# A change to a kernel

A Trainium2 kernel in Tile. Each change is traced through the code before it is run; then its result is given, and at the end why.

## The inputs

From the reference program:

~~~python
kernel_name = 'mk_adj_preln_d2_adj_512_650f68'
~~~

The reference program's inputs, by name, type and shape:

~~~text
x: float32 [2708, 512]
adj: float32 [2708, 2708]
L0_gnn_W: float32 [8, 512, 64]
L0_gnn_b: float32 [8, 64]
L0_gnn_a_self: float32 [8, 64]
L0_gnn_a_neigh: float32 [8, 64]
L1_gnn_W1: float32 [512, 64]
L1_gnn_W2: float32 [64, 64]
L1_gnn_W3: float32 [512, 64]
L1_gnn_U1: float32 [2, 512, 512]
L1_gnn_U2: float32 [2, 512, 512]
L1_gnn_U3: float32 [2, 512, 512]
L1_gnn_gamma: float32 [512]
L1_gnn_beta: float32 [512]
~~~

## The kernel

This version passes the check below. Parts that the changes do not touch are left out, as marked.

~~~python
import math
from contextlib import ExitStack
import concourse.bass as bass
import concourse.tile as tile
from concourse import mybir
from concourse.masks import make_identity
from concourse._compat import with_exitstack
# ... lines 8 to 13 stand in the diff
AX = mybir.AxisListType
PSUM = bass.MemoryType.PSUM
DRAM = bass.MemoryType.DRAM
PE = mybir.EngineType.PE
ACT = mybir.EngineType.Activation
DVE = mybir.EngineType.DVE
SP = mybir.EngineType.SP
P = 128
LEAKY_ALPHA = 0.2
LN_EPS = 1e-5
P_NUC = 0.9
X_LO = math.exp(-4.0)
# ... lines 26 to 35 stand in the diff
    tc: tile.TileContext,
    x: bass.AP,
    adj: bass.AP,
    adj_t: bass.AP,
    w_gat: bass.AP,
    b_gat: bass.AP,
    a_self: bass.AP,
    a_neigh: bass.AP,
    w1: bass.AP,
    w2: bass.AP,
# ... lines 46 to 52 left out
):
    nc = tc.nc
    N, D = x.shape
    H, _, DH = w_gat.shape
    DA = w1.shape[1]
    STEPS = u1.shape[0]
    assert D == H * DH == 512 and STEPS == 2 and DA == 64
    KD = D // P
    NT = -(-N // P)
    rows = [min(P, N - i * P) for i in range(NT)]
    cols = [slice(i * P, i * P + rows[i]) for i in range(NT)]
    NFULL = N // P
    NCH = -(-N // 512)
    CW = -(-(-(-N // NCH)) // 4) * 4
    chunks = [(c, min(c + CW, N)) for c in range(0, N, CW)]
    TG = 4
    tgroups = [list(range(g, min(g + TG, NT))) for g in range(0, NT, TG)]
    G = 2
    pairs = [list(range(g, min(g + G, NT))) for g in range(0, NT, G)]
    quads = [list(range(g, min(g + 2 * G, NT))) for g in range(0, NT, 2 * G)]
    dram = ctx.enter_context(tc.tile_pool(name="dram", bufs=1, space=DRAM))
    const = ctx.enter_context(tc.tile_pool(name="const", bufs=1))
    x1_d = dram.tile([N, D], F32, name="x1_d")
    y_d = dram.tile([N, D], F32, name="y_d")
    kq_d = dram.tile([P, N], F32, name="kq_d")
# ... lines 78 to 81 left out
    xfb_d = dram.tile([2, N, D], F32, name="xfb_d")
    xa_d = dram.tile([N, D], F32, name="xa_d")
    en_d = dram.tile([H, N], F32, name="en_d")
    ident = const.tile([P, P], F32, name="ident")
    make_identity(nc, ident)
    ident_b = const.tile([P, P], BF16, name="ident_b")
    nc.vector.tensor_copy(ident_b, ident)
    q_t = [const.tile([P, P], F32, name=f"q_t{i}") for i in range(2 * G)]
    for q in q_t:
        nc.gpsimd.memset(q, 0.0)
    nhalf = const.tile([P, 1], F32, name="nhalf")
    nc.vector.memset(nhalf, -0.5)
    rsum = const.tile([P, NT], F32, name="rsum")
    csum = const.tile([P, NT], F32, name="csum")
    rinv = const.tile([P, NT], F32, name="rinv")
    cinv = const.tile([P, NT], F32, name="cinv")
# ... lines 98 to 104 stand in the diff
        nc.vector.bn_stats(st[:pr], src)
# ... lines 106 to 112 stand in the diff
            nc.tensor.transpose(pt[:, k, :pr], src[:pr, k * P:(k + 1) * P], ident[:pr, :pr])
        dst = pool.tile([P, KD, P], F32, name=name)
        nc.scalar.copy(dst[:, :, :pr], pt[:, :, :pr])
        return dst
    C = 1.0 - LEAKY_ALPHA
    DV = DH + 1
    HG = 4
    hgroups = [list(range(g, min(g + HG, H))) for g in range(0, H, HG)]
    nchunks = [(c, min(c + 512, N)) for c in range(0, N, 512)]
    with ExitStack() as l0:
        big = l0.enter_context(tc.tile_pool(name="l0", bufs=1))
# ... lines 124 to 131 left out
        with tc.tile_pool(name="l0w", bufs=1) as wp, tc.tile_pool(name="l0p", bufs=2) as pp, \
                tc.tile_pool(name="l0ps", bufs=2, space=PSUM) as ps:
# ... lines 134 to 140 left out
            for i, vec in enumerate((a_self, a_neigh)):
                v_b = pp.tile([P, D], F32, name="v_b")
                nc.sync.dma_start(out=v_b, in_=row_bcast(vec, D))
                for k in range(KD):
                    prod = pp.tile([P, D], F32, name="prod")
                    nc.vector.tensor_mul(prod, w_sb[:, k, :], v_b)
                    nc.vector.tensor_reduce(wa[:, k, i * H:(i + 1) * H],
                                            prod.rearrange("p (h d) -> p h d", h=H),
                                            axis=AX.X, op=OP.add)
            hs = wp.tile([P, KD, NT], F32, name="hs")
            r_t = wp.tile([H, N], F32, name="r_t")
            for t in range(NT):
                pr = rows[t]
                xt = pp.tile([P, D], F32, name="xt", bufs=3)
                nc.sync.dma_start(out=xt[:pr], in_=x[cols[t], :])
                h = pp.tile([P, D], F32, name="h")
                layernorm(pp, xt[:pr], h[:pr], pr)
# ... lines 158 to 162 left out
                for k in range(KD):
                    nc.scalar.activation(h_t[:, k, :pr], pt[:, k, :pr], AF.Copy,
                                         accum_out=hs[:, k, t:t + 1])
# ... lines 166 to 177 left out
                nc.scalar.activation(fw[:pr, t, :, DH], pe[:pr], AF.Exp)
                nc.scalar.activation(kk[:pr, t, :], pe[:pr], AF.Exp, scale=-C)
                nc.scalar.activation(r_t[:, cols[t]], pr_t[:, :pr], AF.Exp, scale=C)
                nc.vector.tensor_mul(fw[:pr, t, :, :DH],
                                     pf[:pr].rearrange("p (h d) -> p h d", h=H),
                                     fw[:pr, t, :, DH:].to_broadcast([pr, H, DH]))
            nc.sync.dma_start(out=en_d, in_=r_t)
            hsum = wp.tile([P, KD], F32, name="hsum")
            nc.vector.tensor_reduce(hsum, hs, axis=AX.X, op=OP.add)
            psum_f = ps.tile([P, D], F32, name="pf")
            for k in range(KD):
                hsum_b = pp.tile([P, P], F32, name="hsum_b")
                nc.vector.tensor_copy(hsum_b, hsum[:, k:k + 1].to_broadcast([P, P]))
# ... lines 191 to 193 left out
        adjp = l0.enter_context(tc.tile_pool(name="l0adj", bufs=2))
        rbp = l0.enter_context(tc.tile_pool(name="l0r", bufs=2))
        tp = l0.enter_context(tc.tile_pool(name="l0t", bufs=10))
        work = l0.enter_context(tc.tile_pool(name="l0work", bufs=2))
        small = l0.enter_context(tc.tile_pool(name="l0small", bufs=3))
        ps_o = l0.enter_context(tc.tile_pool(name="l0pso", bufs=6, space=PSUM))
        ps_t = l0.enter_context(tc.tile_pool(name="l0pst", bufs=1, space=PSUM))
# ... lines 201 to 207 left out
        for ci, (n0, n1) in enumerate(nchunks):
            cw = n1 - n0
            tiles = [t for t in range(NT) if n0 <= t * P < n1]
# ... lines 211 to 215 left out
            for t in range(NT):
                pr = rows[t]
                a_c.append(adjp.tile([P, 512], F32, name="a_c", bufs=NT + 2))
                nc.sync.dma_start(out=a_c[t][:pr, :cw], in_=adj_t[cols[t], n0:n1])
                s_c = small.tile([P, 512], BF16, name="s_c", bufs=4)
                wide = min(512, NT * P - n0)
                if pr < P or cw < wide:
                    nc.gpsimd.memset(s_c, 0.0)
                nc.scalar.activation(s_c[:pr, :cw], a_c[t][:pr, :cw], AF.Copy,
                                     accum_out=cpart[:pr, t, ci:ci + 1])
# ... lines 226 to 228 left out
                nc.sync.dma_start(out=s_d[t * P:(t + 1) * P, n0:n0 + wide], in_=s_c[:, :wide])
            for t in tiles:
                row_sums(t)
            o_t = work.tile([DV, H, 512], F32, name="o_t", bufs=1)
            for grp in hgroups:
                po = [ps_o.tile([DV, 512], F32, name="po") for _ in grp]
                for t in range(NT):
                    pr = rows[t]
                    for i, hd in enumerate(grp):
                        e = tp.tile([P, 512], F32, name="e")
                        nc.vector.scalar_tensor_tensor(e[:pr, :cw], r_b[:pr, hd, :cw], kk[:pr, t, hd:hd + 1],
                                                       a_c[t][:pr, :cw], op0=OP.max, op1=OP.mult)
                        nc.tensor.matmul(po[i][:, :cw], lhsT=fw[:pr, t, hd, :], rhs=e[:pr, :cw],
                                         start=(t == 0), stop=(t == NT - 1))
                for i, hd in enumerate(grp):
                    nc.scalar.copy(o_t[:, hd, :cw], po[i][:, :cw])
            for t in tiles:
                pr = rows[t]
# ... lines 247 to 251 left out
                den = small.tile([P, H], F32, name="den")
                pos = []
                for g, grp in enumerate(hgroups):
                    pn = ps_t.tile([P, HG, DV], F32, name=f"pn{g}")
                    for i, hd in enumerate(grp):
                        nc.tensor.transpose(pn[:pr, i, :], o_t[:, hd, c0:c0 + pr], ident[:DV, :DV])
                    nc.vector.tensor_scalar(den[:pr, grp[0]:grp[-1] + 1], pn[:pr, :, DH],
                                            lone_n[:pr, t:t + 1], None, op0=OP.add)
                    pos.append(pn)
                rden = small.tile([P, H], F32, name="rden")
                nc.vector.reciprocal(rden[:pr], den[:pr])
                for pn, grp in zip(pos, hgroups):
                    s = slice(grp[0], grp[-1] + 1)
                    nc.vector.scalar_tensor_tensor(
                        o3[:pr, s, :], fsum.rearrange("p (h d) -> p h d", h=H)[:pr, s, :],
                        lone[:pr, t:t + 1], pn[:pr, :, :DH], op0=OP.mult, op1=OP.add)
                nc.gpsimd.tensor_mul(o3[:pr], o3[:pr], rden[:pr].unsqueeze(2).to_broadcast([pr, H, DH]))
                nc.gpsimd.tensor_add(o[:pr], o[:pr], b_b[:pr])
                nc.vector.scalar_tensor_tensor(o[:pr], o[:pr], 0.0, xt[:pr], op0=OP.max, op1=OP.add)
                nc.gpsimd.dma_start(out=x1_d[cols[t], :], in_=o[:pr])
        if NFULL:
            nc.vector.tensor_reduce(csum[:, :NFULL], cpart[:, :NFULL, :], axis=AX.X, op=OP.add)
        if NFULL < NT:
            nc.vector.tensor_reduce(csum[:rows[-1], NFULL:], cpart[:rows[-1], NFULL:, :], axis=AX.X, op=OP.add)
    for r, c0, c1 in [(P, 0, NFULL), (rows[-1], NFULL, NT)]:
        if c0 == c1:
            continue
        s = (slice(0, r), slice(c0, c1))
        for v, inv in ((rsum, rinv), (csum, cinv)):
            nc.vector.tensor_scalar(v[s], v[s], 1.0, 1e-12, op0=OP.add, op1=OP.max)
            nc.vector.reciprocal(inv[s], v[s])
        nc.vector.tensor_mul(ratio[s], cinv[s], rsum[s])
    kw = const.tile([P, KD, 2 * DA], F32, name="kw")
    with tc.tile_pool(name="w12", bufs=1) as wp, tc.tile_pool(name="w12ps", bufs=1, space=PSUM) as ps:
        nc.sync.dma_start(out=kw[:, :, :DA], in_=w3.rearrange("(k p) a -> p k a", p=P))
# ... lines 287 to 297 left out
            nc.tensor.matmul(pw[:, k], lhsT=w1_t[:, k], rhs=w2_sb, start=True, stop=True)
        nc.scalar.copy(kw[:, :, DA:], pw)
    def project(psum, v_t, t, dst):
        pr = rows[t]
        pk = psum.tile([P, KD, P], F32, name="t")
        for k in range(KD):
            nc.tensor.matmul(pk[:, 0, :pr], lhsT=kw[:, k, :], rhs=v_t[:, k, :pr],
                             start=(k == 0), stop=(k == KD - 1))
        nc.scalar.copy(dst, pk[:, 0, :pr])
# ... lines 307 to 325 stand in the diff
                nc.scalar.copy(q_t[t % (2 * G)][:DA, :rows[t]], self.kq_s[DA:2 * DA, cols[t]])
        def products(self):
            wide, small, ps_l = self.pools
            for t in self.grp:
                pr = rows[t]
                p = wide.tile([P, N], F32, name="p", bufs=4)
                for c0, c1 in chunks:
                    pl = ps_l.tile([P, 512], F32, name="t")
                    nc.tensor.matmul(pl[:pr, :c1 - c0], lhsT=q_t[t % (2 * G)][:, :pr], rhs=self.kq_s[:, c0:c1],
# ... lines 335 to 464 stand in the diff
            v.reciprocal(fr, cut)
            v.tensor_mul(over, over, fr)
            for i, pr in tiles:
                v.tensor_scalar(junk_b[:pr], ps_[i][:pr], cut[:pr, i:i + 1], None, op0=OP.is_equal)
                v.tensor_tensor_scan(ps_[i][:pr], junk_b[:pr], junk_b[:pr], 0.0, OP.add, OP.bypass)
                v.scalar_tensor_tensor(fr[:pr, i:i + 1], ps_[i][:pr, N - 1:N], 1.0, over[:pr, i:i + 1],
                                       op0=OP.add, op1=OP.subtract)
                v.scalar_tensor_tensor(junk_b[:pr], ps_[i][:pr], fr[:pr, i:i + 1], junk_b[:pr],
                                       op0=OP.is_ge, op1=OP.mult)
                v.scalar_tensor_tensor(keep[i][:pr], junk_b[:pr], 0.0, keep[i][:pr],
                                       op0=OP.is_equal, op1=OP.mult, accum_out=den[:pr, i:i + 1])
        def bisect():
            v.memset(ends[:, 0, 0], X_LO)
            v.memset(ends[:, 1, 0], X_HI)
            for _ in range(BISECT_STEPS):
                v.tensor_add(cur[:, 0], ends[:, 0, 0], ends[:, 1, 0])
                v.tensor_scalar(cur[:, 0], cur[:, 0], 0.5, None, op0=OP.mult)
                v.tensor_mul(th, cur[:, 0], cur[:, 0])
                v.tensor_mul(th, th, th)
                for i, pr in tiles:
                    v.scalar_tensor_tensor(junk_b[:pr], ps_[i][:pr], th[:pr, i:i + 1], ps_[i][:pr],
                                           op0=OP.is_ge, op1=OP.mult, accum_out=cur[:pr, 2, i:i + 1])
                v.tensor_tensor(side[:, 0], cur[:, 2], thr, op=OP.is_ge)
                v.tensor_tensor(side[:, 1], cur[:, 2], thr, op=OP.is_lt)
                v.copy_predicated(ends[:, 0, 0], side[:, 0], cur[:, 0])
                v.copy_predicated(ends[:, 1, 0], side[:, 1], cur[:, 0])
            v.tensor_mul(d, ends[:, :, 0], ends[:, :, 0])
            v.tensor_mul(d, d, d)
            half = junk.shape[1]
            for i, pr in tiles:
                v.scalar_tensor_tensor(keep[i][:pr], ps_[i][:pr], d[:pr, 1, i:i + 1], ps_[i][:pr],
                                       op0=OP.is_ge, op1=OP.mult, accum_out=over[:pr, i:i + 1])
                v.scalar_tensor_tensor(ps_[i][:pr], ps_[i][:pr], d[:pr, 0, i:i + 1], ps_[i][:pr],
                                       op0=OP.is_ge, op1=OP.mult)
                v.tensor_tensor(ps_[i][:pr], ps_[i][:pr], keep[i][:pr], op=OP.subtract)
                for c0 in range(0, N, half):
                    w = min(half, N - c0)
                    within = ps_[i][:pr, c0:c0 + w]
                    v.tensor_tensor_scan(junk[:pr, :w], within, within, over[:pr, i:i + 1], OP.add, OP.bypass)
                    v.tensor_copy(over[:pr, i:i + 1], junk[:pr, w - 1:w])
                    v.tensor_tensor(junk[:pr, :w], junk[:pr, :w], within, op=OP.subtract)
                    v.scalar_tensor_tensor(within, junk[:pr, :w], thr[:pr, i:i + 1], within,
# ... lines 507 to 534 stand in the diff
            what = what[0] | what[1] | what[2] | what[3]
# ... lines 536 to 551 stand in the diff
        big = pool.tile([P, D], F32, name="split_b")
        low = pool.tile([P, D], F32, name="split_l")
        nc.scalar.mul(big[:pr], x, 4097.0)
        eng.tensor_tensor(low[:pr], big[:pr], x, op=OP.subtract)
        eng.tensor_tensor(dst[:pr, 0], big[:pr], low[:pr], op=OP.subtract)
        nc.gpsimd.tensor_tensor(dst[:pr, 1], x, dst[:pr, 0].bitcast(F32), op=OP.subtract)
    def split_rows(pool, eng, x, t, to):
        hl = pool.tile([P, 2, D], F32R, name="split_hl")
        if rows[t] < P:
            nc.gpsimd.memset(hl.bitcast(F32), 0.0)
        split(pool, eng, x, hl, rows[t])
        nc.gpsimd.dma_start(out=to[t * P:(t + 1) * P], in_=hl.bitcast(F32))
    for s in range(STEPS):
        last = s == STEPS - 1
        with ExitStack() as st:
            big = st.enter_context(tc.tile_pool(name=f"s{s}big", bufs=1))
            wide = st.enter_context(tc.tile_pool(name=f"s{s}wide", bufs=2))
            sp = st.enter_context(tc.tile_pool(name=f"s{s}sp", bufs=4 if last else 3))
            work = st.enter_context(tc.tile_pool(name=f"s{s}work", bufs=2))
            up = st.enter_context(tc.tile_pool(name=f"s{s}u", bufs=4))
            parts = None if last else st.enter_context(tc.tile_pool(name=f"s{s}parts", bufs=1))
            small = st.enter_context(tc.tile_pool(name=f"s{s}small", bufs=2))
            ps_t = st.enter_context(tc.tile_pool(name=f"s{s}pst", bufs=2, space=PSUM))
            ps_a = st.enter_context(tc.tile_pool(name=f"s{s}psa", bufs=2, space=PSUM))
            ps_s = st.enter_context(tc.tile_pool(name=f"s{s}pss", bufs=1, space=PSUM))
            va = big.tile([P, NT, D], F32, name="va")
            kq_s = big.tile([P, N], F32, name="kq")
            if not last:
                for t in range(NT):
                    pr = rows[t]
                    x1 = work.tile([P, D], F32, name="xw", bufs=2)
                    nc.sync.dma_start(out=x1[:pr], in_=x1_d[cols[t], :])
                    layernorm(small, x1[:pr], va[:pr, t, :], pr)
# ... lines 585 to 588 left out
            else:
                h = (NT - NT % G - G) * P
                for c in (slice(0, h), slice(h, N)):
                    nc.sync.dma_start(out=kq_s[:, c], in_=kq_d[:, c])
                for t in range(NT):
                    nc.sync.dma_start(out=va[:rows[t], t, :], in_=xa_d[cols[t], :])
# ... lines 595 to 598 left out
            def part(half, b):
# ... lines 600 to 604 left out
                if last or first:
                    half[:] = [ps_s.tile([P, D], F32, name=f"q{i}") for i in range(len(quad))]
                hl_d = (fhl_d if first else bhl_d) if last else vhl_d
                cs = range(NT) if last else range(0, NT // 2) if first else range(NT // 2, NT)
                steps = []
                def product(c):
                    hl = sp.tile([P, 2, D], F32R, name="hl")
                    nc.sync.dma_start(out=hl.bitcast(F32), in_=hl_d[c * P:(c + 1) * P])
                    s_b = sp.tile([P, 2 * G * P], BF16, name="s_b", bufs=3)
                    nc.sync.dma_start(out=s_b[:, :w], in_=s_d[c * P:(c + 1) * P, quad[0] * P:quad[0] * P + w])
                    s_r = sp.tile([P, 2 * G * P], F32R, name="s_r", bufs=3 if last else 2)
                    nc.gpsimd.tensor_copy(s_r[:, :w], s_b[:, :w])
                    for j in range(len(quad)):
                        for h in range(2):
                            nc.tensor.matmul(half[j], lhsT=s_r[:, j * P:(j + 1) * P], rhs=hl[:, h],
                                             start=(c == 0 and h == 0), stop=(c == NT - 1 and h == 1))
                def scaled(t, ps, i, inv, to):
                    pr = rows[t]
                    x = work.tile([P, D], F32, name="xe")
                    nc.scalar.activation(x[:pr], ps[:pr], AF.Copy, scale=inv[:pr, t:t + 1])
                    nc.gpsimd.dma_start(out=xfb_d[i, cols[t], :], in_=x[:pr])
                    if not last:
                        split_rows(parts, nc.gpsimd, x[:pr], t, to)
                steps += [lambda c=c: product(c) for c in cs]
                if last or not first:
                    for j, t in enumerate(quad):
                        if first or not last:
                            steps.append(lambda j=j, t=t: scaled(t, half[j], 0, rinv, fhl_d))
                        if not first:
                            steps.append(lambda j=j, t=t: scaled(t, half[j], 1, cinv, bhl_d))
                return steps
            def diffused(grp):
                out_ = []
                for i in range(2):
                    for t in grp:
                        x = work.tile([P, D], F32, name=f"x{i}")
                        nc.sync.dma_start(out=x[:rows[t]], in_=xfb_d[i, cols[t], :])
                        out_.append(x)
                return out_[:len(grp)], out_[len(grp):]
            def attended(grp, keep, rden, fills, others, then):
                def turned(i, t, cs):
                    pr = rows[t]
                    pt = ps_t.tile([P, TG, P], F32, name="t")
                    at = work.tile([P, TG, P], F32, name="at")
                    for j, c in enumerate(cs):
                        nc.tensor.transpose(pt[:rows[c], j, :pr], keep[i][:pr, cols[c]], ident[:pr, :pr])
                    full = sum(rows[c] == P for c in cs)
                    for r, j0, j1 in ((P, 0, full), (rows[cs[-1]], full, len(cs))):
                        if j0 < j1:
                            nc.scalar.copy(at[:r, j0:j1, :pr], pt[:r, j0:j1, :pr])
                    return at
                steps = [(i, t, cs) for i, t in enumerate(grp) for cs in tgroups]
                at = turned(*steps[0])
                xa = []
                total = len(others)
# ... lines 660 to 667 stand in the diff
                        nc.tensor.matmul(pa[:pr], lhsT=at[:rows[c], j, :pr], rhs=va[:rows[c], c, :],
                                         start=(c == 0), stop=(c == NT - 1))
                    while others and len(others) * len(steps) > total * (len(steps) - 1 - n):
                        others.pop(0)()
                    if cs[-1] == NT - 1:
                        xa.append(work.tile([P, D], F32, name="xa"))
                        nc.scalar.activation(xa[i][:pr], pa[:pr], AF.Copy, scale=rden[:pr, i:i + 1])
                        if not last:
                            nc.gpsimd.dma_start(out=xa_d[cols[t], :], in_=xa[i][:pr])
                    at = nxt
                return xa, at
            def turned_rows(grp, v):
                return [transposed(up, ps_t, v[i], rows[t], "v_t") for i, t in enumerate(grp)]
            def mixed(grp, v_t, xb, xa):
                pz = [ps_a.tile([P, D], F32, name="a") for _ in grp]
                for n, u in enumerate((u1, u2, u3)):
                    nxt = turned_rows(grp, (xb, xa)[n]) if n < 2 else None
                    for k in range(KD):
                        u_k = up.tile([P, D], F32, name="u_k", bufs=4 if last else 3)
                        nc.sync.dma_start(out=u_k, in_=u[s, k * P:(k + 1) * P, :])
                        for i, t in enumerate(grp):
                            nc.tensor.matmul(pz[i][:rows[t]], lhsT=v_t[i][:, k, :rows[t]], rhs=u_k,
                                             start=(n == 0 and k == 0), stop=(n == 2 and k == KD - 1))
                    if n == 2 and not last:
                        for i, t in enumerate(grp):
                            kq = small.tile([P, P], F32, name="kq_t", bufs=1)
                            project(ps_t, v_t[i], t, kq[:, :rows[t]])
                            nc.gpsimd.dma_start(out=kq_d[:, cols[t]], in_=kq[:, :rows[t]])
                    v_t = nxt
                out_ = []
                for i, t in enumerate(grp):
                    pr = rows[t]
                    y = work.tile([P, D], F32, name="yo")
                    nc.scalar.copy(y[:pr], pz[i][:pr])
                    z = work.tile([P, D], F32, name="xw", bufs=2) if last else va[:, t, :]
                    if last:
                        nc.sync.dma_start(out=z[:pr], in_=y_d[cols[t], :])
                    nc.gpsimd.tensor_tensor(y[:pr], y[:pr], z[:pr], op=OP.add)
                    if not last:
                        nc.gpsimd.dma_start(out=y_d[cols[t], :], in_=y[:pr])
# ... lines 708 to 717 stand in the diff
                nc.gpsimd.dma_start(out=out[cols[t], :], in_=y[:pr])
            pools = (wide, small, ps_t)
            NP = len(pairs)
            with tc.manual_schedule(engines={PE, ACT, DVE, SP}):
# ... lines 722 to 728 stand in the diff
                lg[1].queries()
                for step in part(half, 0):
                    step()
                done = []
                ready = None
                for g in range(-1, NP):
                    fills = []
                    if g + 2 < NP:
                        lg[g + 2].products()
# ... lines 738 to 751 stand in the diff
                            xf, xb = diffused(pairs[g])
                            xa, v_t = attended(pairs[g], keep, rden, fills, others, lambda: turned_rows(pairs[g], xf))
                        for step in others:
                            step()
                        if g >= 0:
                            done.extend(mixed(pairs[g], v_t, xb, xa))
# ... lines 758 to 769 stand in the diff
_OUTS = [((2708, 512), 'float32')]
def kernel(**inputs):
    import numpy as _np
    import concourse.bacc as _bacc
    import concourse.tile as _tile
    from concourse import mybir as _mybir
    from concourse.bass_utils import run_bass_kernel_spmd as _run
    nc = _bacc.Bacc("TRN2", target_bir_lowering=False, num_devices=1)
    arrays, args = {}, []
    for name in _INS:
# ... lines 780 to 782 left out
        args.append(nc.dram_tensor(f"in_{name}_dram", a.shape, _mybir.dt.from_np(a.dtype), kind="ExternalInput").ap())
    for i, (shape, dtype) in enumerate(_OUTS):
        dt = _mybir.dt.from_np(_np.dtype(dtype))
        args.append(nc.dram_tensor(f"out_{i}_dram", shape, dt, kind="ExternalOutput").ap())
    with _tile.TileContext(nc) as tc:
        kernel_body(tc, *args)
# ... lines 789 to 791 left out
~~~

## The check

Each version is built for the chip and then run in the instruction-level simulator with its race detector on. The run must end, and the outputs must be finite and agree with the reference within bounds. A version can fail by a data race, a semaphore race, a deadlock, NaN or inf, wrong values, a read of memory that it has not written, or a refusal by the build. The simulator fills memory that was never written with NaN and refuses most reads of bytes that still belong to an earlier tile. Tile gives a tile its slot at its first write; tiles of one tag take their slots in the order in which the code first writes them, while other ready work may be reordered; a deadlock over slots is found when the kernel is built.

## Change 1, to the kernel above

~~~diff
--- before.py
+++ after.py
@@ -8,6 +8,7 @@
 F32 = mybir.dt.float32
 BF16 = mybir.dt.bfloat16
 I32 = mybir.dt.int32
+U8 = mybir.dt.uint8
 F32R = mybir.dt.float32r
 AF = mybir.ActivationFunctionType
 OP = mybir.AluOpType
@@ -26,10 +27,13 @@
 X_HI = 1.003
 BISECT_STEPS = 28
 GUESS = ((0.715, -0.82, 0.4), (0.711, -0.798, 0.392))
+ABOUT = (0.9, 1.0, 1.1)
 CURVE = 0.4
-AIM = 4.0
 CAP = 0.06
-EVALS = (4, 7)
+AIM = (4.0, 8.0)
+ROUNDS = (2, 4)
+MORE_ROUNDS = 3
+NEXT = (8, 16)
 @with_exitstack
 def kernel_body(
     ctx: ExitStack,
@@ -98,7 +102,7 @@
     ratio = const.tile([P, NT], F32, name="ratio")
     def row_bcast(ap, n):
         return bass.AP(tensor=ap.tensor, offset=ap.offset, ap=[[0, P], [1, n]])
-    def layernorm(pool, src, dst, pr):
+    def layernorm(pool, src, dst, pr, later=False):
         st = pool.tile([P, 6], F32, name="ln_st")
         mv = pool.tile([P, 2], F32, name="ln_mv")
         rs = pool.tile([P, 1], F32, name="ln_rs")
@@ -106,7 +110,11 @@
         nc.vector.bn_aggr(mv[:pr], st[:pr])
         nc.gpsimd.tensor_scalar(rs[:pr], mv[:pr, 1:2], LN_EPS, None, op0=OP.add)
         nc.gpsimd.tensor_tensor(rs[:pr], rs[:pr], nhalf[:pr], OP.pow)
-        nc.vector.tensor_scalar(dst, src, mv[:pr, 0:1], rs[:pr], op0=OP.subtract, op1=OP.mult)
+        def scale():
+            nc.vector.tensor_scalar(dst, src, mv[:pr, 0:1], rs[:pr], op0=OP.subtract, op1=OP.mult)
+        if later:
+            return scale
+        scale()
     def transposed(pool, psum, src, pr, name):
         pt = psum.tile([P, KD, P], F32, name="t")
         for k in range(KD):
@@ -307,19 +315,27 @@
     sides = const.tile([P, 2, G], F32, name="sides")
     nc.vector.memset(sides[:, 0], 0.0)
     nc.vector.memset(sides[:, 1], 1.0)
-    guess = const.tile([P, STEPS], F32, name="guess")
+    powers = const.tile([P, STEPS, 2, G], F32, name="powers")
     for s in range(STEPS):
-        nc.vector.memset(guess[:, s:s + 1], GUESS[s][2])
+        for i in range(2):
+            nc.vector.memset(powers[:, s, i], GUESS[s][i])
+    NA = len(ABOUT)
     class Logits:
         def __init__(self, pools, s, grp, kq_s):
             self.pools, self.s, self.grp, self.kq_s = pools, s, grp, kq_s
             _, small, _ = pools
             self.tot = small.tile([P, G], F32, name="tot")
-            self.half = small.tile([P, 2, G], F32, name="half")
-            self.x0 = small.tile([P, G], F32, name="x0")
-            if any(rows[t] < P for t in grp) or len(grp) < G:
-                nc.gpsimd.memset(self.tot, 1.0)
-                nc.gpsimd.memset(self.half, 1.0)
+            self.half = small.tile([P, G], F32, name="half")
+            self.pts = small.tile([P, NA, 3, G], F32, name="pts")
+            self.th = small.tile([P, NA, G], F32, name="th_a")
+            self.thr, self.top, self.cap = (small.tile([P, G], F32, name=n) for n in ("thr", "top", "cap"))
+            self.nth = small.tile([P, NA, G], F32, name="nth", bufs=1)
+            self.above = small.tile([P, NA, G], F32, name="above", bufs=1)
+            self.signs = small.tile([P, NA, G], F32, name="signs", bufs=1)
+            self.ragged = any(rows[t] < P for t in grp) or len(grp) < G
+            if self.ragged:
+                for x in (self.tot, self.half, self.above, self.signs, self.pts):
+                    nc.gpsimd.memset(x, 1.0)
             self.p = []
         def queries(self):
             for t in self.grp:
@@ -335,130 +351,155 @@
                                      start=True, stop=True)
                     nc.scalar.copy(p[:pr, c0:c1], pl[:pr, :c1 - c0])
                 self.p.append(p)
-        def exp(self):
+        def exp(self, looks=True):
             _, small, _ = self.pools
+            gp = nc.gpsimd
             nmx = small.tile([P, 2, G], F32, name="nmx1")
             for i, t in enumerate(self.grp):
                 pr = rows[t]
                 nc.vector.tensor_reduce(nmx[:pr, 0, i:i + 1], self.p[i][:pr], axis=AX.X, op=OP.max, negate=True)
-            def root(i, pr, p, j):
-                if j == 0:
-                    nc.scalar.mul(nmx[:pr, 1, i:i + 1], nmx[:pr, 0, i:i + 1], 0.5)
-                w = slice(0, N // 2) if j == 0 else slice(N // 2, N)
-                junk = small.tile([P, N // 2], BF16, name="junk_h", bufs=1)
-                nc.scalar.activation(junk[:pr, :w.stop - w.start], p[:pr, w], AF.Exp, scale=0.5,
-                                     bias=nmx[:pr, 1, i:i + 1], accum_out=self.half[:pr, j, i:i + 1])
-            def full(i, pr, p):
-                nc.scalar.activation(p[:pr], p[:pr], AF.Exp, bias=nmx[:pr, 0, i:i + 1],
+            def over(i, func, **kw):
+                pr = rows[self.grp[i]]
+                junk = small.tile([P, N], U8, name="junk_a", bufs=1)
+                nc.scalar.activation(junk[:pr], self.p[i][:pr], func, **kw)
+            def root(i, pr):
+                nc.scalar.mul(nmx[:pr, 1, i:i + 1], nmx[:pr, 0, i:i + 1], 0.5)
+                over(i, AF.Exp, scale=0.5, bias=nmx[:pr, 1, i:i + 1], accum_out=self.half[:pr, i:i + 1])
+            def full(i, pr):
+                nc.scalar.activation(self.p[i][:pr], self.p[i][:pr], AF.Exp, bias=nmx[:pr, 0, i:i + 1],
                                      accum_out=self.tot[:pr, i:i + 1])
-            def guess_x():
-                lt = small.tile([P, G], F32, name="lt")
-                lh = small.tile([P, G], F32, name="lh")
-                ga, gb, _ = GUESS[self.s]
-                nc.gpsimd.tensor_tensor(self.half[:, 0], self.half[:, 0], self.half[:, 1], op=OP.add)
-                nc.scalar.activation(lt, self.tot, AF.Ln)
-                nc.scalar.activation(lh, self.half[:, 0], AF.Ln)
-                nc.scalar.mul(lt, lt, ga)
-                for i in range(G):
-                    nc.scalar.activation(lh[:, i:i + 1], lh[:, i:i + 1], AF.Identity, scale=gb, bias=lt[:, i:i + 1])
-                nc.scalar.activation(self.x0, lh, AF.Exp, bias=guess[:, self.s:self.s + 1])
+            def points():
+                x0 = small.tile([P, 2, G], F32, name="x0")
+                gp.tensor_tensor(x0[:, 0], self.tot, powers[:, self.s, 0], op=OP.pow)
+                gp.tensor_tensor(x0[:, 1], self.half, powers[:, self.s, 1], op=OP.pow)
+                gp.tensor_tensor(x0[:, 0], x0[:, 0], x0[:, 1], op=OP.mult)
+                gp.tensor_scalar(x0[:, 0], x0[:, 0], math.exp(GUESS[self.s][2]), X_LO * 1.5, op0=OP.mult, op1=OP.max)
+                for j, m in enumerate(ABOUT):
+                    gp.tensor_scalar(self.pts[:, j, 0], x0[:, 0], m, 0.9995, op0=OP.mult, op1=OP.min)
+                gp.tensor_tensor(self.th, self.pts[:, :, 0], self.pts[:, :, 0], op=OP.mult)
+                gp.tensor_tensor(self.th, self.th, self.th, op=OP.mult)
+                gp.tensor_scalar(self.nth, self.th, -1.0, None, op0=OP.mult)
+                gp.tensor_scalar(self.thr, self.tot, P_NUC, None, op0=OP.mult)
+                gp.tensor_scalar(self.top, self.tot, 1.0 + CURVE, None, op0=OP.mult)
+                gp.tensor_scalar(self.cap, self.tot, CAP, None, op0=OP.mult)
+            def masses():
+                gp.tensor_scalar(self.signs, self.signs, 0.5, 0.5 * N, op0=OP.mult, op1=OP.add)
+                gp.tensor_tensor(self.signs, self.signs, self.th, op=OP.mult)
+                gp.tensor_tensor(self.pts[:, :, 2], self.signs, self.above, op=OP.add)
             steps = []
             for i, t in enumerate(self.grp):
-                args = (i, rows[t], self.p[i])
-                steps += [lambda a=args: root(*a, 0), lambda a=args: root(*a, 1), lambda a=args: full(*a)]
-            return steps + [guess_x]
-    def search(lg, evals, early, late):
-        (wide, small, _), grp, ps_, tot, x0 = lg.pools, lg.grp, lg.p, lg.tot, lg.x0
+                steps += [lambda a=(i, rows[t]): root(*a), lambda a=(i, rows[t]): full(*a)]
+            steps.append(points)
+            if looks:
+                for i, t in enumerate(self.grp):
+                    for j in range(NA):
+                        for func, to in ((AF.Relu, self.above), (AF.Sign, self.signs)):
+                            def look(i=i, j=j, pr=rows[t], func=func, to=to):
+                                over(i, func, bias=self.nth[:pr, j, i:i + 1], accum_out=to[:pr, j, i:i + 1])
+                            steps.append(look)
+                steps.append(masses)
+            return steps
+    def search(lg, looked, early, late):
+        (wide, small, _), grp, ps_, tot, thr, s = lg.pools, lg.grp, lg.p, lg.tot, lg.thr, lg.s
         v = nc.vector
+        nx = NEXT[s]
         tiles = [(i, rows[t]) for i, t in enumerate(grp)]
-        ragged = any(pr < P for _, pr in tiles) or len(tiles) < G
         junk = wide.tile([P, -(-N // 4) * 2], F32, name="junk", bufs=1)
         junk_b = junk.bitcast(BF16)[:, :N]
         keep = [wide.tile([P, N], F32, name="keep") for _ in tiles]
         def vec(name, *shape, dtype=F32):
-            return small.tile([P, *shape, G], dtype, name=name)
-        thr = vec("thr")
-        v.tensor_scalar(thr, tot, P_NUC, None, op0=OP.mult)
+            return small.tile([P, *shape, G], dtype, name=name, bufs=1)
         ends = vec("ends", 2, 3)
         cur = vec("cur", 3)
         th = vec("th")
         g0 = vec("g0")
-        top = vec("top")
-        if ragged:
+        if lg.ragged:
             v.memset(cur, 0.0)
-        v.tensor_scalar(cur[:, 0], x0, X_LO * 1.5, 0.99, op0=OP.max, op1=OP.min)
-        v.tensor_mul(th, cur[:, 0], cur[:, 0])
-        v.tensor_mul(th, th, th)
-        v.tensor_scalar(top, tot, 1.0 + CURVE, None, op0=OP.mult)
-        cap = vec("cap")
-        v.tensor_scalar(cap, tot, CAP, None, op0=OP.mult)
-        def aim(dst):
-            v.scalar_tensor_tensor(dst, th, AIM, cap, op0=OP.mult, op1=OP.min)
+        def aim(dst, th):
+            v.scalar_tensor_tensor(dst, th, AIM[s], lg.cap, op0=OP.mult, op1=OP.min)
             v.scalar_tensor_tensor(dst, tot, 1.0 - P_NUC + CURVE, dst, op0=OP.mult, op1=OP.add)
             v.reciprocal(dst, dst)
-        aim(g0)
+        def mass(i, pr, th, dst):
+            v.scalar_tensor_tensor(junk_b[:pr], ps_[i][:pr], th, ps_[i][:pr],
+                                   op0=OP.is_ge, op1=OP.mult, accum_out=dst)
+        if not looked:
+            for j in range(NA):
+                for i, pr in tiles:
+                    mass(i, pr, lg.th[:pr, j, i:i + 1], lg.pts[:pr, j, 2, i:i + 1])
+        aim(g0, lg.th[:, NA // 2])
         v.tensor_scalar(ends[:, 0, 1], tot, CURVE, None, op0=OP.mult)
-        v.tensor_copy(ends[:, 1, 1], top)
+        v.tensor_copy(ends[:, 1, 1], lg.top)
         v.reciprocal(ends[:, :, 1], ends[:, :, 1])
         v.tensor_tensor(ends[:, :, 1], ends[:, :, 1], g0.unsqueeze(1).to_broadcast([P, 2, G]), op=OP.subtract)
         v.memset(ends[:, 0, 0], X_LO)
         v.memset(ends[:, 1, 0], X_HI)
         v.tensor_copy(ends[:, 0, 2], tot)
         v.memset(ends[:, 1, 2], 0.0)
+        pg = lg.pts[:, :, 1]
+        v.tensor_tensor(pg, lg.top.unsqueeze(1).to_broadcast([P, NA, G]), lg.pts[:, :, 2], op=OP.subtract)
+        v.reciprocal(pg, pg)
+        v.tensor_tensor(pg, pg, g0.unsqueeze(1).to_broadcast([P, NA, G]), op=OP.subtract)
+        below = vec("below", 2, NA, dtype=I32)
+        for e, order, op in ((0, range(NA), OP.is_ge), (1, reversed(range(NA)), OP.is_lt)):
+            v.tensor_scalar(below[:, e], pg, 0.0, None, op0=op)
+            for j in order:
+                v.copy_predicated(ends[:, e], below[:, e, j].unsqueeze(1).to_broadcast([P, 3, G]), lg.pts[:, j])
         side = vec("side", 2, dtype=I32)
         d = vec("d", 2)
         fr = vec("fr")
-        for it in range(evals):
-            if it == 2 and evals > 4:
-                v.tensor_copy(fr, g0)
-                aim(g0)
-                v.tensor_tensor(fr, fr, g0, op=OP.subtract)
-                v.tensor_tensor(ends[:, :, 1], ends[:, :, 1], fr.unsqueeze(1).to_broadcast([P, 2, G]), op=OP.add)
-            for i, pr in tiles:
-                v.scalar_tensor_tensor(junk_b[:pr], ps_[i][:pr], th[:pr, i:i + 1], ps_[i][:pr],
-                                       op0=OP.is_ge, op1=OP.mult, accum_out=cur[:pr, 2, i:i + 1])
-            v.tensor_tensor(fr, top, cur[:, 2], op=OP.subtract)
-            v.reciprocal(fr, fr)
-            v.tensor_tensor(cur[:, 1], fr, g0, op=OP.subtract)
-            v.scalar_tensor_tensor(side, cur[:, 1].unsqueeze(1).to_broadcast([P, 2, G]), 0.0, sides,
-                                   op0=OP.is_ge, op1=OP.not_equal)
-            v.copy_predicated(ends, side.unsqueeze(2).to_broadcast([P, 2, 3, G]),
-                              cur.unsqueeze(1).to_broadcast([P, 2, 3, G]))
-            if it == 1:
-                early()
-            if it == evals - 1:
-                break
-            v.tensor_tensor(d, ends[:, 1, 0:2], ends[:, 0, 0:2], op=OP.subtract)
-            if evals > 4:
+        def rounds(n, aim_at=()):
+            for it in range(n):
+                v.tensor_tensor(d, ends[:, 1, 0:2], ends[:, 0, 0:2], op=OP.subtract)
                 v.tensor_scalar(d[:, 1], d[:, 1], -1e-12, None, op0=OP.min)
-            v.reciprocal(fr, d[:, 1])
-            v.tensor_mul(fr, fr, ends[:, 0, 1])
-            v.tensor_scalar(fr, fr, -0.95, -0.05, op0=OP.max, op1=OP.min)
-            v.tensor_mul(fr, fr, d[:, 0])
-            v.tensor_tensor(cur[:, 0], ends[:, 0, 0], fr, op=OP.subtract)
-            v.tensor_mul(th, cur[:, 0], cur[:, 0])
+                v.reciprocal(fr, d[:, 1])
+                v.tensor_mul(fr, fr, ends[:, 0, 1])
+                v.tensor_scalar(fr, fr, -0.95, -0.05, op0=OP.max, op1=OP.min)
+                v.tensor_mul(fr, fr, d[:, 0])
+                v.tensor_tensor(cur[:, 0], ends[:, 0, 0], fr, op=OP.subtract)
+                v.tensor_mul(th, cur[:, 0], cur[:, 0])
+                v.tensor_mul(th, th, th)
+                if it in aim_at:
+                    v.tensor_copy(fr, g0)
+                    aim(g0, th)
+                    v.tensor_tensor(fr, fr, g0, op=OP.subtract)
+                    v.tensor_tensor(ends[:, :, 1], ends[:, :, 1], fr.unsqueeze(1).to_broadcast([P, 2, G]), op=OP.add)
+                for i, pr in tiles:
+                    mass(i, pr, th[:pr, i:i + 1], cur[:pr, 2, i:i + 1])
+                v.tensor_tensor(fr, lg.top, cur[:, 2], op=OP.subtract)
+                v.reciprocal(fr, fr)
+                v.tensor_tensor(cur[:, 1], fr, g0, op=OP.subtract)
+                v.scalar_tensor_tensor(side, cur[:, 1].unsqueeze(1).to_broadcast([P, 2, G]), 0.0, sides,
+                                       op0=OP.is_ge, op1=OP.not_equal)
+                v.copy_predicated(ends, side.unsqueeze(2).to_broadcast([P, 2, 3, G]),
+                                  cur.unsqueeze(1).to_broadcast([P, 2, 3, G]))
+                if it == 0 and aim_at is not None and not begun:
+                    begun.append(early())
+        begun = []
+        rounds(ROUNDS[s], (0,) if s else ())
+        low = vec("low", dtype=I32)
+        short = vec("short", dtype=I32)
+        kept = vec("kept", 2)
+        def choose():
+            v.tensor_tensor(low, ends[:, 0, 2], thr, op=OP.is_lt)
+            v.tensor_copy(kept[:, 0], ends[:, 1, 0])
+            v.tensor_copy(kept[:, 1], ends[:, 1, 2])
+            v.copy_predicated(kept[:, 0], low, ends[:, 0, 0])
+            v.copy_predicated(kept[:, 1], low, ends[:, 0, 2])
+            v.tensor_mul(th, kept[:, 0], kept[:, 0])
             v.tensor_mul(th, th, th)
-        low = vec("low", dtype=I32)
-        kept = vec("kept", 2)
-        v.tensor_tensor(low, ends[:, 0, 2], thr, op=OP.is_lt)
-        v.tensor_copy(kept[:, 0], ends[:, 1, 0])
-        v.tensor_copy(kept[:, 1], ends[:, 1, 2])
-        v.copy_predicated(kept[:, 0], low, ends[:, 0, 0])
-        v.copy_predicated(kept[:, 1], low, ends[:, 0, 2])
-        v.tensor_mul(th, kept[:, 0], kept[:, 0])
-        v.tensor_mul(th, th, th)
-        mass = kept[:, 1]
-        v8 = small.tile([P, G, 8], F32, name="v8")
-        s8 = small.tile([P, G, 8], F32, name="s8")
+        choose()
+        vn = small.tile([P, G, nx], F32, name="vn", bufs=1)
+        sn = small.tile([P, G, nx], F32, name="sn", bufs=1)
         cut = vec("cut")
-        den = vec("den1")
+        den = small.tile([P, G], F32, name="den1")
         over = vec("over")
-        flag = small.tile([P, 32], F32, name="flag")
-        flag_t = small.tile([P, 32], F32, name="flag_t")
-        flag_i = small.tile([P, 1], I32, name="flag_i")
-        if ragged:
-            v.memset(v8, 1.0)
-            v.memset(s8, 1.0)
+        tied = vec("tied")
+        flag = small.tile([P, 32], F32, name="flag", bufs=1)
+        flag_t = small.tile([P, 32], F32, name="flag_t", bufs=1)
+        flag_i = small.tile([P, 4], I32, name="flag_i", bufs=1)
+        if lg.ragged:
+            v.memset(vn, 1.0)
+            v.memset(sn, 1.0)
             v.memset(den, 1.0)
         def ties():
             v.tensor_tensor(over, den, thr, op=OP.subtract)
@@ -507,28 +548,39 @@
                                            op0=OP.is_lt, op1=OP.mult)
                 v.scalar_tensor_tensor(keep[i][:pr], keep[i][:pr], 1.0, ps_[i][:pr],
                                        op0=OP.mult, op1=OP.add, accum_out=den[:pr, i:i + 1])
-        def finish(again):
+        def finish(go):
             for i, pr in tiles:
                 v.scalar_tensor_tensor(keep[i][:pr], ps_[i][:pr], th[:pr, i:i + 1], ps_[i][:pr],
                                        op0=OP.is_lt, op1=OP.mult)
-                v.max(v8[:pr, i], keep[i][:pr])
-                v.tensor_tensor_scan(s8[:pr, i], v8[:pr, i], v8[:pr, i], mass[:pr, i:i + 1], OP.add, OP.bypass)
-            v.tensor_tensor(s8, s8, v8, op=OP.subtract)
-            v.tensor_tensor(s8, s8, thr.unsqueeze(2).to_broadcast([P, G, 8]), op=OP.is_lt)
-            v.scalar_tensor_tensor(s8, s8, 0.0, v8, op0=OP.is_equal, op1=OP.add)
-            v.tensor_reduce(cut, s8, axis=AX.X, op=OP.min)
+                for e in range(0, nx, 8):
+                    if e:
+                        v.match_replace(keep[i][:pr], vn[:pr, i, e - 8:e], keep[i][:pr], 0.0)
+                    v.max(vn[:pr, i, e:e + 8], keep[i][:pr])
+                v.tensor_tensor_scan(sn[:pr, i], vn[:pr, i], vn[:pr, i], kept[:pr, 1, i:i + 1], OP.add, OP.bypass)
+            v.tensor_tensor(short, sn[:, :, nx - 1], thr, op=OP.is_lt)
+            v.tensor_tensor(sn, sn, vn, op=OP.subtract)
+            v.tensor_tensor(sn, sn, thr.unsqueeze(2).to_broadcast([P, G, nx]), op=OP.is_lt)
+            rest = small.tile([P, G, nx], F32, name="rest", bufs=1)
+            v.scalar_tensor_tensor(rest, sn, 0.0, vn, op0=OP.is_equal, op1=OP.mult)
+            v.scalar_tensor_tensor(sn, sn, 0.0, vn, op0=OP.is_equal, op1=OP.add)
+            v.tensor_reduce(cut, sn, axis=AX.X, op=OP.min)
+            v.tensor_tensor(rest, rest, cut.unsqueeze(2).to_broadcast([P, G, nx]), op=OP.is_equal)
+            v.tensor_reduce(tied, rest, axis=AX.X, op=OP.max)
             for i, pr in tiles:
                 v.scalar_tensor_tensor(keep[i][:pr], ps_[i][:pr], cut[:pr, i:i + 1], ps_[i][:pr],
                                        op0=OP.is_ge, op1=OP.mult, accum_out=den[:pr, i:i + 1])
             v.memset(flag, 0.0)
+            v.tensor_tensor(fr, vn[:, :, nx - 1], cut, op=OP.is_lt)
+            v.tensor_scalar(fr, fr, 1e-5, 1.0, op0=OP.mult, op1=OP.add)
+            v.tensor_mul(fr, fr, thr)
             v.tensor_tensor(over, den, cut, op=OP.subtract)
-            v.tensor_tensor(over, over, thr, op=OP.is_ge)
-            v.scalar_tensor_tensor(fr, thr, 1.0 - 2e-6, den, op0=OP.mult, op1=OP.is_gt)
-            v.scalar_tensor_tensor(over, fr, 3.0, over, op0=OP.mult, op1=OP.max)
+            v.tensor_tensor(over, over, fr, op=OP.is_ge)
+            v.tensor_tensor(over, over, tied, op=OP.max)
+            v.scalar_tensor_tensor(over, short, 3.0, over, op0=OP.mult, op1=OP.max)
             for i, pr in tiles:
                 v.tensor_tensor(flag[:pr, 0:1], flag[:pr, 0:1], over[:pr, i:i + 1], op=OP.max)
             v.transpose(flag_t, flag)
-            v.tensor_reduce(flag_i, flag_t, axis=AX.X, op=OP.max)
+            v.tensor_reduce(flag_i[:, 0:1], flag_t, axis=AX.X, op=OP.max)
             what = [nc.values_load(flag_i[q * 32:q * 32 + 1, 0:1], engines=[DVE], min_val=0, max_val=3,
                                    skip_runtime_bounds_check_because="maximum of flags of 0, 1 and 3")
                     for q in range(4)]
@@ -536,16 +588,19 @@
             for arm in tc.Switch({DVE: what - (what >> 1)}, 3):
                 if arm == 1:
                     ties()
-                elif arm == 2 and not again:
-                    v.scalar_tensor_tensor(low, thr, 1.0 - 2e-6, den, op0=OP.mult, op1=OP.is_gt)
-                    v.copy_predicated(th, low, v8[:, :, 7])
-                    v.copy_predicated(mass, low, den)
-                    finish(True)
+                elif arm == 2 and go == 0:
+                    rounds(MORE_ROUNDS)
+                    choose()
+                    finish(1)
+                elif arm == 2 and go == 1:
+                    v.copy_predicated(th, short, vn[:, :, nx - 1])
+                    v.copy_predicated(kept[:, 1], short, den)
+                    finish(2)
                 elif arm == 2:
                     bisect()
         late()
-        finish(False)
-        rden = vec("rden1")
+        finish(0)
+        rden = small.tile([P, G], F32, name="rden1")
         v.reciprocal(rden, den)
         return keep, rden
     def split(pool, eng, x, dst, pr):
@@ -660,8 +715,10 @@
                 for n, (i, t, cs) in enumerate(steps):
                     pr = rows[t]
                     nxt = turned(*steps[n + 1]) if n + 1 < len(steps) else then()
-                    if fills and n + 1 >= len(tgroups):
-                        fills.pop(0)()
+                    if n >= 2:
+                        for step in fills[:2]:
+                            step()
+                        del fills[:2]
                     if cs[0] == 0:
                         pa = ps_a.tile([P, D], F32, name="a")
                     for j, c in enumerate(cs):
@@ -708,10 +765,13 @@
                     out_.append((t, y))
                 return out_
             def normed(t, y):
+                scale = layernorm(small, y[:rows[t]], y[:rows[t]], rows[t], later=True)
+                return lambda: stored(t, y, scale)
+            def stored(t, y, scale):
                 pr = rows[t]
                 x1 = work.tile([P, D], F32, name="xw", bufs=2)
                 nc.sync.dma_start(out=x1[:pr], in_=x1_d[cols[t], :])
-                layernorm(small, y[:pr], y[:pr], pr)
+                scale()
                 nc.gpsimd.tensor_mul(y[:pr], y[:pr], g_b[:pr])
                 nc.gpsimd.tensor_add(y[:pr], y[:pr], be_b[:pr])
                 nc.gpsimd.tensor_add(y[:pr], y[:pr], x1[:pr])
@@ -722,7 +782,7 @@
                 lg = [Logits(pools, s, grp, kq_s) for grp in pairs[:1]]
                 lg[0].queries()
                 lg[0].products()
-                for step in lg[0].exp():
+                for step in lg[0].exp(looks=False):
                     step()
                 half = []
                 lg += [Logits(pools, s, grp, kq_s) for grp in pairs[1:2]]
@@ -738,14 +798,14 @@
                     if g + 3 < NP:
                         lg.append(Logits(pools, s, pairs[g + 3], kq_s))
                         lg[g + 3].queries()
-                    if last:
-                        for t, y in done:
-                            normed(t, y)
+                    norms = [normed(t, y) for t, y in done] if last else []
                     done = []
                     others = part(half, g + 2)
                     def early(g=g):
                         if g + 2 < NP:
                             fills.extend(lg[g + 2].exp())
+                        for rest in norms:
+                            rest()
                     def late(g=g):
                         if g >= 0:
                             keep, rden = ready
@@ -758,12 +818,14 @@
                         for step in fills:
                             step()
                     if g + 1 < NP:
-                        ready = search(lg[g + 1], EVALS[s], early, late)
+                        ready = search(lg[g + 1], g >= 0, early, late)
                     else:
+                        for rest in norms:
+                            rest()
                         late()
                 if last:
-                    for t, y in done:
-                        normed(t, y)
+                    for rest in [normed(t, y) for t, y in done]:
+                        rest()
 _INS = ['x', 'adj', 'adj_t', 'L0_gnn_W', 'L0_gnn_b', 'L0_gnn_a_self', 'L0_gnn_a_neigh',
         'L1_gnn_W1', 'L1_gnn_W2', 'L1_gnn_W3', 'L1_gnn_U1', 'L1_gnn_U2', 'L1_gnn_U3',
         'L1_gnn_gamma', 'L1_gnn_beta']
~~~

### Trace

**Step 1. Hunks in order.** N=2708, NT=22, rows[21]=20, NP=11, G=2.
- `U8`, new constants `ABOUT`, `ROUNDS`, `MORE_ROUNDS`, `NEXT`, and `AIM` as a pair.
- `layernorm(later=True)` defers the reads of `ln_mv`, `ln_rs` (pool `small`, bufs=2).
- `powers` replaces `guess`. `Logits` gains `pts`, `th_a`, `thr`, `top`, `cap` (bufs=2) and `nth`, `above`, `signs` (bufs=1), with ragged memsets.
- `exp`: U8 `junk_a` [P,N], GpSimd `points` and `masses`, Relu/Sign `look` steps.
- `search`: `vec` tiles bufs=1, `looked`, `rounds`, `choose`, `vn`/`sn`.
- `finish`: `match_replace`, `short`, `tied`, `rest`, three levels.
- `attended`: two fills per step from n=2.
- `normed` split into statistics and `stored`.
- Driver: `lg[0].exp(looks=False)`, `norms`, `looked = g >= 0`.

**Step 2. Which `lg` does `looked` describe?** The loop starts at g=-1 with `search(lg[0], False, ...)`, and `mass` fills `pts[:, j, 2]` on VectorE. `early` at g=-1 queues `lg[1].exp()` with looks. The steps run in `late` through `for step in fills`. At g=0, `search(lg[1], True)` reads `pts[:, :, 2]`, written by `masses`. At g=8 `lg[10].exp()` is queued, and g=9 searches it. Flag and writer match on every trip.

**Step 3. Does `early` always run?** `begun = []` is bound before `rounds(ROUNDS[s], ...)`. At it=0, `aim_at` is `()` or `(0,)`, never None, so `early()` runs once and `begun` becomes `[None]`. The `rounds(MORE_ROUNDS)` call in the arm skips it. At g=10 the else branch runs `norms` itself.

**Step 4. Unwritten reads for full pairs.** `points` writes `pts[:, j, 0]`, `th`, `nth`, `thr`, `top`, `cap` on all 128 partitions from `tot` and `half`, both written by `accum_out` for i=0,1. `pg` writes `pts[:, :, 1]` before `copy_predicated` reads `pts[:, j]`. For lg[0], `above` and `signs` are neither written nor read. For lg[10] (tile 21 has 20 rows) the memsets cover `tot`, `half`, `above`, `signs`, `pts`, and `cur`, `vn`, `sn`, `den` in `search`. `short`, `tied`, `rest` are written in `finish` before use. No read precedes its write here.

**Step 5. The ragged memsets on bufs=1 tags.** `Logits.__init__` for pair g+3 runs at the top of trip g: `lg.append(Logits(pools, s, pairs[g + 3], kq_s))`. The only ragged pair is 10, built at g=7. There `nc.gpsimd.memset(x, 1.0)` is the first write of `above` and `signs` of lg[10].
- lg[8]: exp queued at g=6, `masses` released its `above` and `signs` in `late(6)`.
- g=7, top: the memset takes the single `above` slot for lg[10], and likewise `signs`.
- g=7, `late`: the looks of lg[9] write `above` of lg[9] through `accum_out=to[:pr, j, i:i + 1]`. That first write comes later in code and needs the one slot.
- lg[10] releases the slot only after its own looks and `masses`, queued at g=8.

**Step 6. Does the wait close into a cycle?** ACT is under `tc.manual_schedule(engines={PE, ACT, DVE, SP})`, and the look of lg[9] stands in code before every look of lg[10]. The cycle also holds without engine order:
- The looks of lg[10] read `nth` of lg[10], bufs=1, written by `points` at g=8.
- `nth` of lg[9] is first written at g=7 and holds that slot until the looks of lg[9] have read it.
- The looks of lg[9] wait for `above`/`signs`, held by lg[10] until its looks run.

Tiles of one tag are first written in code order, so the memset cannot be pushed behind the lg[9] write even though GpSimd may be reordered. `junk_a` (bufs=1) gives the same chain: the tiles of lg[9]'s looks precede those of lg[10]. The cycle is closed.

**Step 7. Why the same pattern holds at bufs=2.** For `tot`: at the top of g=7, lg[8].tot is live until `search` at g=7 ends, and lg[10].tot takes the second slot. lg[9].tot is first written in `late(7)`. In the passing code the last read of lg[8].tot falls in the evaluation loop before `late()`, so the slot is free. In the new code `aim` reads `tot` inside `rounds(MORE_ROUNDS)` only if `it in aim_at`, which is `()` there, so the last read still precedes `late()`. For `pts`, lg[8] is last read in the `below` loop before `rounds`; lg[10] holds one slot, lg[9] takes the other. Two slots suffice for these; one does not for `above` and `signs`.

**Step 8. `top`, `thr`, `cap` across `finish`.** lg[g+1].top and thr are read in `finish` arms after `late()`, where `points` writes those of lg[g+2]. That is two live tiles in two slots, with no memset. lg[g+3] writes a trip later.

**Step 9. Deferred layernorm.** `done` holds two tiles, so `ln_mv` and `ln_rs` each have two live tiles at bufs=2, released by `scale()` in `early` before the next `norms`. `xw` in `stored` is released by the add of `x1`, ahead of `mixed`. `den1` and `rden1` keep bufs=2, which `ready` needs across a trip.

**Step 10. Fills count.** exp yields 4+1+12+1=18 steps. `attended` has 2×6=12 steps; n=2..11 offers 20 places. Any remainder runs in `for step in fills`.

**Step 11. Operands and space.** The GpSimd operations touch SBUF only; `OP.pow` with two tensors is the form of the `rs` line. An activation with a U8 output and an accumulator: the Trainium skill does not say whether it is refused. `short` and `low` are I32 predicates; `short` as a stream input converts to fp32. `junk_a` is 2708 bytes against 2708 for `junk_h`; `vec` tiles shrink to one slot; the total cannot be formed from the printed lines. `small.tile(..., name=n)` names `thr`, `top`, `cap`, no longer made by `vec`; `th_a` is distinct from `th`.

**Step 12. Values.** The mass from looks is sum(relu(p−th)) + th·(0.5·sum(sign)+0.5·N), the mass above th except for exact ties counted half. The bracket picks the last j with `pg >= 0` for the low end and the smallest j with `pg < 0` for the high end, which is consistent. No wrong value is certain.

**Step 13. Weighing.** The slot cycle on `above`/`signs` at g=7 is fixed by code order and appears already in s=0, on every schedule, and is found when the kernel is built. A refusal of the U8 output or of space is only possible, and the space total rests on unprinted lines. The forecast is a deadlock over slots: the ragged memset of lg[10] takes the single slot two stages ahead of use, and the looks of lg[9] can never get it.

Verdict before the run: it deadlocks (chance of passing: 5 in 100).

### Result

The version deadlocked.

~~~text
DeadlockException: Deadlock detected!
Tile above_14827 (needed by I-16244, InstActivation from kernel.py::364) is waiting for a slot of tag 'above' (without tag= or offset=, a tile's tag is its name) of pool 's0small' (bufs=1); all of that tag's slots are held by above_15961.
Tile keep_15972 (needed by I-16609, InstTensorScalarPtr from kernel.py::553) is waiting for a slot of tag 'keep' (without tag= or offset=, a tile's tag is its name) of pool 's0wide' (bufs=2); all of that tag's slots are held by keep_14837, keep_15971.
Tile u_k_16532 (needed by I-16533, InstDMACopy from kernel.py::744) is waiting for a slot of tag 'u_k' (without tag= or offset=, a tile's tag is its name) of pool 's0u' (bufs=3); all of that tag's slots are held by u_k_16520, u_k_16524, u_k_16528.
If the tiles on a line above must be live at the same time, raise bufs= for their tag or give some of them another tag.
  line 849, in kernel: with _tile.TileContext(nc) as tc:
~~~

## Trying a fix

Step 5 found this fault: above_14827 is the tile of lg[9], above_15961 that of lg[10], memset in the constructor; keep_15972 and u_k_16532 wait behind the stuck look. A repair must move the memsets of above and signs past the masses of lg[9]; exp supplies that without another slot.

~~~diff
--- before.py
+++ after.py
@@ -335,5 +335,5 @@
             self.ragged = any(rows[t] < P for t in grp) or len(grp) < G
             if self.ragged:
-                for x in (self.tot, self.half, self.above, self.signs, self.pts):
+                for x in (self.tot, self.half, self.pts):
                     nc.gpsimd.memset(x, 1.0)
             self.p = []
@@ -392,4 +392,7 @@
             steps.append(points)
             if looks:
+                if self.ragged:
+                    for x in (self.above, self.signs):
+                        gp.memset(x, 1.0)
                 for i, t in enumerate(self.grp):
                     for j in range(NA):
~~~

The call of exp for lg[10] comes in early at g=8, after late at g=7 has issued the masses of lg[9], so each single slot passes on in code order. The memsets still precede the partial looks. No space is added. What remains is anything the deadlock hid: the negative signs written to a U8 output, the tile rest taken inside the arms, and values. The patch itself carries little risk. Chance of passing: 80 in 100.

The patched version produced NaN or inf.

~~~text
NonfiniteError: rden1_21083 has 5 nonfinite elements, 3.90625%
~~~

### A second try, on top of the first

The slot fault is gone; a fault in values that it hid now shows. The message gives 5 of 128 elements: a column of rden1, so den is likely zero in 5 rows. finish tests short on sn, a sum over nx values, while den sums every p at or above cut. When more equal values than the nx slots hold lie at the last one, sn stays under thr though den reaches it. At go == 1 den becomes kept[:, 1]; finish(2) then finds every prefix at thr, adds 1.0 to all of vn, and cut exceeds every p: den is 0, unflagged. The removed test on den sent such rows to ties. The changed short line set this off. A repair must keep short only where den is under thr as well.

~~~diff
--- before.py
+++ after.py
@@ -574,4 +574,6 @@
                                        op0=OP.is_ge, op1=OP.mult, accum_out=den[:pr, i:i + 1])
             v.memset(flag, 0.0)
+            v.tensor_tensor(fr, den, thr, op=OP.is_lt)
+            v.scalar_tensor_tensor(short, short, 1.0, fr, op0=OP.mult, op1=OP.mult)
             v.tensor_tensor(fr, vn[:, :, nx - 1], cut, op=OP.is_lt)
             v.tensor_scalar(fr, fr, 1e-5, 1.0, op0=OP.mult, op1=OP.add)
~~~

With both tests, den copied into kept[:, 1] is below thr, so the first prefix counts and cut stays a value of p. Rows with a long tie have den - cut at or above thr where too much is kept, get flag 1 and go to ties. The patch takes no tile. Risks are another source of the zero, since the rows are inferred, the treatment of equal values by match_replace, and the final comparison. Chance of passing: 62 in 100.

The patched version passed the check.

The runs confirm both hunks together, though not on a chip; the second was not run alone. That `den` is zero in the 5 rows, and that they hold long ties, is inferred. `sn` and `den` are also summed in different orders, so rounding too can set `short` where `den` reaches `thr`; the second hunk covers both.

"So the first prefix counts" holds only up to rounding: `finish` adds `vn` to `kept[:, 1]` and subtracts it again in fp32, so a `den` just below `thr` can still come out at `thr`. The removed lines kept a margin of `1.0 - 2e-6` there, and the patch keeps none. "Go to ties" holds where no other row of the pair has flag 3, since one arm is taken for the whole pair.

The patch removes the slot cycle and, up to that rounding, the way to a zero `den`; it gives up the early memsets of `above` and `signs` and adds two VectorE instructions to each `finish`. "A repair must move the memsets" is too strong: a second slot each would also break the cycle, and "must keep short" likewise names one repair among several.

## Why change 1 failed

The deciding rule is the check's: a tile gets its slot at its first write, and tiles of one tag are first written in code order. A ragged memset in a constructor is a first write one trip ahead of use. In the passing kernel the same place was safe for `tot` and `half`, which had two slots.

The second fault has its own rule: a row that lacks mass and a row with too many equal values must be told apart before `den` is handed on. In the new `finish`, a sum over `nx` values cannot tell them apart, since a tie at `cut` can reach past those values. The removed line had compared `den` with `thr`. Handing `den` on as `kept[:, 1]` is sound only while it is below `thr`. The build stops at the slot cycle and yields no program, so the second fault shows only once that cycle is gone.

On a chip. The build stops while the instructions are being ordered, so no program exists and nothing reaches a chip.

The trace in hindsight. Steps 5 and 6 decided the failure of the version as it stood.

Step 7 has two false statements. "lg[8].tot is live until `search` at g=7 ends": its last read precedes `late()`. "falls in the evaluation loop": that holds for s=1; for s=0 `evals` is 4, `aim` is skipped in the loop, and the last read is `v.tensor_copy(ends[:, 0, 2], tot)` before it.

Step 13: "two stages ahead of use" is one trip, from the memset at g=7 to the looks at g=8.

Step 9 says that `ready` needs `den1` across a trip; `search` returns `keep, rden`, and `den` is last read by `v.reciprocal(rden, den)` inside `search`, so only `rden1` lives across a trip. Even that does not need two slots: `late()` reads the old `rden1` before the new one is first written.

Step 11 left the U8 output and the space total open. The patched version keeps `junk_a` and the same tiles and passed, so the build accepts both.

Step 12 checked the masses and the bracket but not the arms. It passed over the new test for `short`, and so the trace missed the second fault.

To carry over. When a change adds tiles to an object built trips ahead in a software pipeline, find each tile's first write, including memsets that only the ragged group runs. Where an earlier group first-writes the same tag later in the code, check that a slot comes free for it without waiting on that group's own work. When a change replaces the test that picks a fallback arm, follow each kind of row on which the two tests differ, here rows with long ties, through every arm.
